# A change to a kernel

A Trainium2 kernel in raw Bass. Each change is traced through the code before it is run; then its result is given, and at the end why.

## The inputs

The reference program's inputs, by name, type and shape:

~~~text
x: float32 [32, 32, 128]
ctx_1024: float32 [32, 257, 128]
L0_xattn_wq: float32 [128, 128]
L0_xattn_bq: float32 [128]
L0_xattn_wk: float32 [128, 128]
L0_xattn_bk: float32 [128]
L0_xattn_wv: float32 [128, 128]
L0_xattn_bv: float32 [128]
L0_xattn_wo: float32 [128, 128]
L0_xattn_bo: float32 [128]
L0_attn_WA: float32 [128, 128]
L0_attn_WB: float32 [128, 128]
L0_attn_WAf: float32 [128, 128]
L0_attn_WBf: float32 [128, 128]
L0_attn_w1: float32 [1, 128]
L0_attn_w2: float32 [1, 128]
L0_attn_b: float32 [1]
L0_attn_Wc: float32 [1, 128]
L0_ffn_gate_kernel: float32 [128, 8]
L0_ffn_w0: float32 [8, 128, 512]
L0_ffn_w1: float32 [8, 128, 512]
L0_ffn_wo: float32 [8, 512, 128]
~~~

## The kernel

This version passes the check below. Parts that the changes do not touch are left out, as marked.

~~~python
from contextlib import ExitStack
import concourse.bass as bass
from concourse import mybir
F32 = mybir.dt.float32
F32R = mybir.dt.float32r
BF16 = mybir.dt.bfloat16
F16 = mybir.dt.float16
I32 = mybir.dt.int32
U32 = mybir.dt.uint32
ALU = mybir.AluOpType
ACT = mybir.ActivationFunctionType
AX = mybir.AxisListType
B, SQ, D = 32, 32, 128
SKV = 257
KEYS = 256
H, HD = 16, 8
G, J = 4, 4
TOK = B * SQ
NT = TOK // 128
BPT = 128 // SQ
# ... lines 21 to 28 left out
STORED = SLOT_TILES - LATE
TABLE_ROWS = TOPK * TOK
ROW = D + 2
EPS = 1e-5
Q_SCALE = float(HD) ** -0.5
W_Q, W_K, W_V, W_O, W_B, W_BF = (slice(n * D, (n + 1) * D) for n in range(6))
V_BQ, V_BK, V_BV, V_W1, V_W2, V_B = (slice(n, n + 1) for n in range(6))
KV_BUFS, CTX_BUFS = 4, 3
SHIFT_AHEAD = 4
# ... lines 38 to 45 stand in the diff
            return stack.enter_context(nc.sbuf_tensor(name, shape, dt))
        def sem(name):
            return stack.enter_context(nc.semaphore(name))
        x_tok = sb("x_tok", [128, NT, D])
        x1_tok = sb("x1_tok", [128, NT, D])
        x2_tok = sb("x2_tok", [128, NT, D])
        w_sb = sb("w_sb", [128, 6 * D])
        vec_sb = sb("vec_sb", [128, 6])
        row_sb = sb("row_sb", [128, 1, D])
        gate_sb = sb("gate_sb", [128, E])
        last_sb = sb("last_sb", [128, B])
        ident = sb("ident", [128, 128])
        head_block = sb("head_block", [128, H])
        head_mask = sb("head_mask", [128, J])
        scaled_mask = sb("scaled_mask", [128, J])
        head_rows = sb("head_rows", [128, J, HD])
        query_ident = sb("query_ident", [128, SQ])
        expert_no = sb("expert_no", [128, E])
        norm_tok = sb("norm_tok", [128, NT, D])
        norm_ft = sb("norm_ft", [128, TOK])
        stats = sb("stats", [128, NT, 6])
        mean_var = sb("mean_var", [128, NT, 2])
        var_eps = sb("var_eps", [128, NT])
        minus_half = sb("minus_half", [128, NT])
        rstd = sb("rstd", [128, NT])
        minus_mean = sb("minus_mean", [128, NT])
        shift = sb("shift", [128, NT])
        q_ft = sb("q_ft", [128, TOK])
        qbd_sb = [sb(f"qbd_sb{n}", [128, BPT, J, SQ]) for n in range(2)]
        last_out = sb("last_out", [128, B])
        ctx_sb = [sb(f"ctx_sb{n}", [128, BPT, KEYS]) for n in range(CTX_BUFS)]
        kv_sb = [sb(f"kv_sb{n}", [128, 2, SKV]) for n in range(KV_BUFS)]
        kv_bias = sb("kv_bias", [128, 2, KEYS])
# ... lines 79 to 82 left out
        o_masked = [sb(f"o_masked{n}", [128, J, SQ]) for n in range(2)]
        o_half = [sb(f"o_half{n}", [128, 2, SQ]) for n in range(2)]
        o_ft = sb("o_ft", [128, TOK])
        scales = sb("scales", [128, BPT * G])
        scale_rows = sb("scale_rows", [128, BPT, G, SQ])
# ... lines 88 to 90 left out
        first_ft = sb("first_ft", [128, B, SQ])
        end_ft = sb("end_ft", [128, B, SQ])
# ... lines 93 to 102 left out
        before = sb("before", [128, 128], BF16)
# ... lines 104 to 150 left out
        out_sb = norm_tok
# ... lines 152 to 154 left out
        bank = [stack.enter_context(nc.psum_tensor(f"bank{n}", [128, 512], F32)) for n in range(8)]
        s_bank = bank[0:4]
        pt_bank = bank[4:6]
        kv_bank = bank[6]
        o_bank = bank[7]
        x_in = [sem(f"x_in{n}") for n in range(2)]
        w_in, vec_in, row_in, gate_in, last_in = (
            sem(n) for n in ("w_in", "vec_in", "row_in", "gate_in", "last_in"))
        ctx_in = [sem(f"ctx_in{n}") for n in range(CTX_BUFS)]
        expert_in, table_stored = sem("expert_in"), sem("table_stored")
        slot_in = [sem(f"slot_in{n}") for n in range(SLOT_BUFS)]
        y_stored = [sem(f"y_stored{n}") for n in range(Y_BUFS)]
        plane_in = [sem(f"plane_in{n}") for n in range(2 * TOPK)]
        planes_added, sum_ready, out_done = sem("planes_added"), sem("sum_ready"), sem("out_done")
        kv_done, kv_ready, kv_bias_ready, last_key_ready, qbd_ready = (
            sem(n) for n in ("kv_done", "kv_ready", "kv_bias_ready", "last_key_ready", "qbd_ready"))
        ctx_shifted = sem("ctx_shifted")
        scores_done, max_ready, probs_ready, pt_done, pt0_ready, pt1_ready = (
            sem(n) for n in ("scores_done", "max_ready", "probs_ready", "pt_done", "pt0_ready", "pt1_ready"))
        pv_done, o_masked_ready, o_half_ready, o_added = (
            sem(n) for n in ("pv_done", "o_masked_ready", "o_half_ready", "o_added"))
        masks_ready, scales_ready, scale_rows_ready, spread_done, spread_read, att_ready = (
            sem(n) for n in ("masks_ready", "scales_ready", "scale_rows_ready", "spread_done", "spread_read", "att_ready"))
        slot_turned, slot_ft_ready, gate_half_done, up_half_done, silu_ready, hid_ready = (
            sem(n) for n in ("slot_turned", "slot_ft_ready", "gate_half_done", "up_half_done",
                             "silu_ready", "hid_ready"))
        meta_kept = sem("meta_kept")
        token_no_ready, zero_ready, planes_cleared, late_at_ready, late_spread = (
            sem(n) for n in ("token_no_ready", "zero_ready", "planes_cleared", "late_at_ready", "late_spread"))
        gate_w_ready, up_w_ready, y_done, y_ready = (
            sem(n) for n in ("gate_w_ready", "up_w_ready", "y_done", "y_ready"))
        pool_step, dve_step = sem("pool_step"), sem("dve_step")
# ... lines 187 to 192 stand in the diff
        late_ft_ready, late_q_ready, first_q_ready = sem("late_ft_ready"), sem("late_q_ready"), sem("first_q_ready")
        var_ready = sem("var_ready")
        shift_ready, rstd_ready = sem("shift_ready"), sem("rstd_ready")
        normed, norm_turned, norm_ft_ready, z_ready, edges_ready = (
            [sem(f"{name}{g}") for g in range(len(GROUPS))]
            for name in ("normed", "norm_turned", "norm_ft_ready", "z_ready", "edges_ready"))
        kl_done, kl_ready, wo_done = sem("kl_done"), sem("kl_ready"), sem("wo_done")
        mix_in, mix_ready, vectors_done, mixed_done, gamma_ready, u_x1_ready = (
            sem(n) for n in ("mix_in", "mix_ready", "vectors_done", "mixed_done", "gamma_ready", "u_x1_ready"))
        last_rows_ready = sem("last_rows_ready")
        logits_done, top_ready, top_w_ready, chosen_ready, ranks_done = (
            sem(n) for n in ("logits_done", "top_ready", "top_w_ready", "chosen_ready", "ranks_done"))
        empty_ready, twin_ready, tile_expert_ready, x2_ready = (
            sem(n) for n in ("empty_ready", "twin_ready", "tile_expert_ready", "x2_ready"))
        row_in_tile_ready, at_slot_ready, slot_row_done, slot_row_ready = (
            sem(n) for n in ("row_in_tile_ready", "at_slot_ready", "slot_row_done", "slot_row_ready"))
        first_gather_in, empty_stored = sem("first_gather_in"), sem("empty_stored")
        early_rank_ready, apart_ready = (sem(n) for n in ("early_rank_ready", "apart_ready"))
        pool_at_ready, act_at_ready = ([sem(f"{name}{n}") for n in range(EARLY)] for name in ("pool_at_ready", "act_at_ready"))
        dve_at_ready = sem("dve_at_ready")
        block = stack.enter_context(nc.Block())
        def tile(t):
            return slice(t * 128, (t + 1) * 128)
# ... lines 216 to 233 left out
        def z_batches(g):
            return z_ft[:, group_tokens(g)].rearrange("p (b q) -> p b q", q=SQ)
# ... lines 236 to 239 left out
        def late_step(b):
            i = LATE_TILES[0] + (b - 1) // 2
            if b < 1 or i >= LATE_TILES[1]:
# ... lines 243 to 247 left out
        def _(sp):
            sp.dma_start(x_tok[:, 0, :], x[tile(0), :]).then_inc(x_in[0], 16)
            sp.dma_start(vec_sb[:], vectors).then_inc(vec_in, 16)
            sp.dma_start(x_tok[:, 1:NT, :], x[128:TOK, :].rearrange("(t p) d -> p t d", p=128)).then_inc(x_in[1], 16)
# ... lines 252 to 262 left out
            for i in range(1, B // BPT):
                if i >= CTX_BUFS:
                    sp.wait_ge(kv_done, BPT * (i - CTX_BUFS + 1))
# ... lines 266 to 293 left out
        def _(pool):
# ... lines 295 to 299 left out
            def inverse_roots(nth):
                for g in range(len(GROUPS)):
                    t = group_tiles(g)
                    pool.wait_ge(var_ready, len(GROUPS) * (nth - 1) + g + 1)
                    if g < len(GROUPS) - 1:
                        own(pool.tensor_tensor(rstd[:, t], var_eps[:, t], minus_half[:, t], ALU.pow))
                        pool.tensor_tensor(shift[:, t], minus_mean[:, t], rstd[:, t], ALU.mult).then_inc(shift_ready, 1)
                    else:
                        pool.tensor_tensor(rstd[:, t], var_eps[:, t], minus_half[:, t], ALU.pow).then_inc(rstd_ready, 1)
# ... lines 309 to 315 stand in the diff
                    pool.tensor_tensor(shift[:, t], minus_mean[:, t], rstd[:, t], ALU.mult).then_inc(head_shift, 1)
            def late_normalise(i):
                pool.tensor_scalar(norm_tok[:, i, :], x_tok[:, i, :], mean_var[:, i, 0:1], rstd[:, i:i + 1],
                                   ALU.subtract, ALU.mult).then_inc(late_normed, 1)
            own(pool.memset(minus_half[:], -0.5))
            own(pool.memset(ident[:], 0.0))
            pool.affine_select(out=ident[:], in_=ident[:], compare_op=ALU.not_equal, fill=1.0, base=0,
                               pattern=[[-1, 128]], channel_multiplier=1).then_inc(consts_ready, 1)
            own(pool.memset(head_block[:], 1.0))
            own(pool.affine_select(out=head_block[:], in_=head_block[:], compare_op=ALU.is_ge, fill=0.0,
                                   base=0, pattern=[[-HD, H]], channel_multiplier=1))
            pool.affine_select(out=head_block[:], in_=head_block[:], compare_op=ALU.is_ge, fill=0.0,
                               base=HD - 1, pattern=[[HD, H]], channel_multiplier=-1).then_inc(blocks_ready, 1)
            head_inverse_roots(0)
            head_inverse_roots(1)
            def expert_constants():
                own(pool.memset(head_rows[:], 1.0))
                own(pool.affine_select(out=head_rows[:], in_=head_rows[:], compare_op=ALU.is_ge, fill=0.0,
                                       base=0, pattern=[[-SQ, J], [0, HD]], channel_multiplier=1))
                pool.affine_select(out=head_rows[:], in_=head_rows[:], compare_op=ALU.is_ge, fill=0.0,
                                   base=SQ - 1, pattern=[[SQ, J], [0, HD]], channel_multiplier=-1).then_inc(blocks_ready, 1)
                pool.iota(expert_no[:], [[1, E]], base=0, channel_multiplier=0,
                          allow_small_or_imprecise_dtypes=True).then_inc(consts_ready, 1)
# ... lines 339 to 341 left out
                pool.iota(rows_tok[:, :, :, D + 1], [[1, NT], [TOK, TOPK]], base=0, channel_multiplier=NT,
                          allow_small_or_imprecise_dtypes=True).then_inc(consts_ready, 1)
                pool.iota(token_no[:], [[1, NT], [NT, 128]], base=0, channel_multiplier=0,
                          allow_small_or_imprecise_dtypes=True).then_inc(token_no_ready, 1)
                pool.iota(tile_starts[:], [[128, E]], base=0, channel_multiplier=0,
                          allow_small_or_imprecise_dtypes=True).then_inc(consts_ready, 1)
                pool.iota(tile_no[:], [[1, SLOT_TILES]], base=0, channel_multiplier=0,
                          allow_small_or_imprecise_dtypes=True).then_inc(consts_ready, 1)
                pool.iota(row_back[:], [[-TOK, TOPK], [-128, NT]], base=TABLE_ROWS, channel_multiplier=-1,
                          allow_small_or_imprecise_dtypes=True).then_inc(consts_ready, 1)
                pool.iota(no_row[:], [[0, 1]], base=TABLE_ROWS, channel_multiplier=0).then_inc(consts_ready, 1)
                pool.iota(far_slot_nos[:], [[1, 128]], base=-FAR, channel_multiplier=0,
                          allow_small_or_imprecise_dtypes=True).then_inc(consts_ready, 1)
                pool.memset(one_col[:], 1.0).then_inc(consts_ready, 1)
                pool.iota(slot_nos[:], [[1, 128]], base=0, channel_multiplier=0,
                          allow_small_or_imprecise_dtypes=True).then_inc(consts_ready, 1)
                pool.memset(ones[:], 1.0).then_inc(consts_ready, 1)
                own(pool.memset(before[:], 1.0))
                own(pool.memset(expert_before[:], 1.0))
                pool.affine_select(out=before[:], in_=before[:], compare_op=ALU.is_gt, fill=0.0, base=0,
                                   pattern=[[1, 128]], channel_multiplier=-1).then_inc(consts_ready, 1)
                pool.affine_select(out=expert_before[:], in_=expert_before[:], compare_op=ALU.is_gt, fill=0.0,
                                   base=0, pattern=[[1, E], [-1, E]], channel_multiplier=0).then_inc(consts_ready, 1)
            def mix_constants(m):
                if m == 0:
                    pool.memset(z_ft[:], 0.0).then_inc(mix_ready, 1)
                    pool.tensor_copy(end_sb[:, 0:D], ident[:])
                    pool.tensor_copy(end_sb[:, D:D + 1], vec_sb[:, V_W2]).then_inc(mix_ready, 1)
                elif m == 1:
                    pool.memset(first_ft[:], 0.0)
                    pool.tensor_tensor(mix_sb[:, 0, 0:D], w_sb[:, W_B], ident[:], ALU.subtract).then_inc(mix_ready, 1)
# ... lines 373 to 375 left out
            def residual(i):
                pool.wait_ge(row_in, 16)
                pool.wait_ge(x_in[min(i, 1)], 16)
                pool.tensor_tensor(x1_tok[:, i, :], x_tok[:, i, :], row_sb[:, 0, :], ALU.add).then_inc(xbo_ready, 1)
            def shift_ctx(b):
# ... lines 381 to 383 left out
                pool.tensor_tensor(rows, rows, last_sb[:, b:b + 1].to_broadcast([128, KEYS]), ALU.subtract
                                   ).then_inc(ctx_shifted, 1)
            def queries(i):
                if i >= 2:
                    pool.wait_ge(scores_done, G * BPT * (i - 1))
                if i < LATE_TILES[0]:
                    pool.wait_ge(head_q_ready, 1)
                else:
                    pool.wait_ge(late_q_ready, i - LATE_TILES[0] + 1)
                shape = [128, BPT, J, SQ]
                pool.tensor_tensor(qbd_sb[i % 2][:],
                                   q_ft[:, tile(i)].rearrange("p (k q) -> p k q", q=SQ).unsqueeze(2).to_broadcast(shape),
                                   head_mask[:].unsqueeze(1).unsqueeze(3).to_broadcast(shape), ALU.mult
                                   ).then_inc(qbd_ready, 1)
            def add_heads(b):
                pool.wait_ge(o_masked_ready, b + 1)
                m, h = o_masked[b % 2], o_half[b % 2]
                pool.tensor_tensor(h[:], m[:, 0:2, :], m[:, 2:4, :], ALU.add).then_inc(o_half_ready, 1)
                pool.wait_ge(o_half_ready, b + 1)
                pool.tensor_tensor(o_ft[:, SQ * b:SQ * (b + 1)], h[:, 0, :], h[:, 1, :], ALU.add).then_inc(o_added, 1)
            def spread_scales(i):
# ... lines 405 to 408 left out
                shape = [128, k.stop * G, SQ]
                pool.tensor_tensor(scale_rows[:, k, :, :].rearrange("p k g q -> p (k g) q"),
                                   scales[:, 0:k.stop * G].unsqueeze(2).to_broadcast(shape),
                                   query_ident[:].unsqueeze(1).to_broadcast(shape), ALU.mult).then_inc(scale_rows_ready, 1)
# ... lines 413 to 416 left out
            pool.wait_ge(masks_ready, 2)
            for b in range(B + 2):
                if b + SHIFT_AHEAD < B:
                    shift_ctx(b + SHIFT_AHEAD)
                if b % BPT == 1 and b + BPT < B:
                    queries(b // BPT + 1)
                if b == B:
                    spread_scales(NT - 1)
                if b >= 2:
# ... lines 426 to 432 stand in the diff
                if b % BPT == 2 and 2 <= b // BPT < 5:
                    mix_constants(b // BPT - 2)
                if b % BPT in (0, 3) and 2 <= b // BPT < 6:
                    residual(2 * (b // BPT - 2) + b % BPT // 3)
            inverse_roots(1)
            pool.wait_ge(normed[2], 1)
            for g in range(len(GROUPS)):
                t = group_tiles(g)
                pool.wait_ge(normed[g], 1)
                pool.tensor_tensor(u_x1[:, t, :], norm_tok[:, t, :], x1_tok[:, t, :], ALU.add).then_inc(u_x1_ready, 1)
# ... lines 443 to 452 left out
            pool.wait_ge(consts_ready, 13)
# ... lines 454 to 477 left out
            for n in range(2):
# ... lines 479 to 481 left out
                pool.tensor_tensor(planes_sb[1][:, t, :], planes_sb[0][:, t, :], planes_sb[1][:, t, :], ALU.add
                                   ).then_inc(planes_added, 1)
        @block.scalar
        def _(act):
            def normalise(nth, g, src, dst):
                act.wait_ge(shift_ready, 2 * (nth - 1) + g + 1)
                for t in group(g):
                    last = act.activation(dst[:, t, :], src[:, t, :], ACT.Identity, scale=rstd[:, t:t + 1],
                                          bias=shift[:, t:t + 1])
                last.then_inc(normed[g], 1)
            def shifted_features(g):
                act.wait_ge(norm_turned[g], 1)
                act.wait_ge(mix_ready, 4)
                u = turn1_bank[g][:, group_columns(g)].rearrange("p (b q) -> p b q", q=SQ)
                act.activation(z_batches(g)[:, :, 1:SQ], u[:, :, 1:SQ], ACT.Copy).then_inc(z_ready[g], 1)
                act.activation(end_ft[:, group_batches(g), SQ - 1:SQ], u[:, :, SQ - 1:SQ], ACT.Copy)
                act.activation(first_ft[:, group_batches(g), 0:1], u[:, :, 0:1], ACT.Copy).then_inc(edges_ready[g], 1)
            def gates(g):
                act.wait_ge(mixed_done, g + 1)
                columns = mixed_bank[g][:, 0:(D + 1) * len(group(g))].rearrange("p (t c) -> p t c", c=D + 1)[:, :, D]
                act.activation(gamma[:, group_tiles(g)], columns, ACT.Sigmoid, bias=vec_sb[:, V_B]).then_inc(gamma_ready, 1)
            def features(g):
                act.wait_ge(norm_turned[g], 2)
                act.activation(norm_ft[:, group_tokens(g)], turn2_bank[g][:, group_columns(g)], ACT.Copy
                               ).then_inc(norm_ft_ready[g], 1)
            act.dma_start(w_sb[:], weights).then_inc(w_in, 16)
            act.dma_start(last_sb[:], ctx_last).then_inc(last_in, 16)
            act.dma_start(ctx_sb[0][:, 0, :], ctx_keys[:, 0, :]).then_inc(ctx_first_in, 16)
# ... lines 510 to 516 stand in the diff
                last.then_inc(head_normed[n], 1)
            def head_features(n, src):
# ... lines 519 to 525 stand in the diff
            act.activation(last_out[:], s_bank[0][:, 0:B], ACT.Identity, bias=vec_sb[:, V_BV]).then_inc(kl_ready, 1)
            def softmax(b):
                if b >= 2:
                    act.wait_ge(pt_done, 2 * (b - 1))
                for g in range(G):
                    act.wait_ge(max_ready, G * b + g + 1)
                    act.activation(p_sb[b % 2][:, g, :], s_bank[g][:, 0:SKV], ACT.Exp, bias=neg_max[b % 2][:, g:g + 1],
                                   accum_out=sums[:, b, g:g + 1]).then_inc(probs_ready, 1)
            def turned(b):
                for t in range(2):
                    act.wait_ge(pt_done, 2 * b + t + 1)
                    if b >= 2:
                        act.wait_ge(pv_done, b - 1)
                    act.activation(pt_sb[b % 2][:, t, :], pt_bank[t][:], ACT.Copy).then_inc((pt0_ready, pt1_ready)[t], 1)
            head_normalise(1)
            for b in range(B + 1):
# ... lines 542 to 548 stand in the diff
            normalise(1, 0, x1_tok, norm_tok)
            shifted_features(0)
            normalise(1, 1, x1_tok, norm_tok)
            shifted_features(1)
            gates(0)
            gates(1)
            normalise(2, 0, x2_tok, rows_tok[:, :, 0, 0:D])
            gates(2)
            features(0)
# ... lines 558 to 564 left out
            act.activation(table_loader[:], minus_half[:, 0:1], ACT.Silu)
# ... lines 566 to 594 left out
            act.wait_ge(consts_ready, 13)
# ... lines 596 to 612 left out
        def _(pe):
            def keep_clock_up(products, free_bank):
                for _ in range(products):
                    pe.matmul(free_bank[:], ident[:], w_sb[:, 0:512], start=True, stop=True)
            def turn(nth, g, src, dst):
                pe.wait_ge(normed[g], nth)
                for n, t in enumerate(group(g)):
                    last = pe.transpose(dst[:, tile(n)], src[:, t, :], ident[:])
                last.then_inc(norm_turned[g], 1)
            def keep_warm(products):
                for _ in range(products):
                    pe.matmul(bank[3][:, 0:128], ident[:], ident[:], start=True, stop=True)
            def head_turn(n, dst):
                pe.wait_ge(head_normed[n], 1)
                first = HEAD_GROUPS[n][0]
                for t in range(*HEAD_GROUPS[n]):
                    last = pe.transpose(dst[:, tile(t - first)], norm_tok[:, t, :], ident[:])
                last.then_inc(head_turned, 1)
            def head_queries(n, dst):
                pe.wait_ge(head_ft_ready, n + 1)
                t = slice(128 * HEAD_GROUPS[n][0], 128 * HEAD_GROUPS[n][1])
                pe.matmul(dst, w_sb[:, W_Q], norm_ft[:, t], start=True, stop=True).then_inc(head_q_done, 1)
            def keys_values(b):
                if b >= 1:
                    pe.wait_ge(kv_ready, b)
                i, k = b // BPT, b % BPT
                if b == 0:
                    pe.wait_ge(first_ctx_shifted, 1)
                else:
                    pe.wait_ge(ctx_shifted, b)
                ctx = ctx_sb[i % CTX_BUFS]
                pe.matmul(kv_bank[:, 0:KEYS], w_sb[:, W_K], ctx[:, k, :], start=True, stop=True)
                for t in range(2):
                    last = pe.matmul(kv_bank[:, KEYS + 128 * t:KEYS + 128 * (t + 1)], ctx[:, k, tile(t)],
# ... lines 647 to 653 stand in the diff
                else:
                    pe.wait_ge(qbd_ready, b // BPT)
                for g in range(G):
                    if b >= 1:
                        pe.wait_ge(probs_ready, G * (b - 1) + g + 1)
                    rows = slice(SQ * g, SQ * (g + 1))
                    pe.matmul(s_bank[g][:, 0:SKV], qbd_sb[b // BPT % 2][rows, b % BPT, :, :].rearrange("p j q -> p (j q)"),
                              kv_sb[b % KV_BUFS][rows, 0, :], start=True, stop=True).then_inc(scores_done, 1)
            def turn_probs(b):
                pe.wait_ge(probs_ready, G * (b + 1))
# ... lines 664 to 669 stand in the diff
            def spread(i):
                pe.wait_ge(scale_rows_ready, i + 1)
                if i == NT - 1:
                    pe.wait_ge(last_rows_ready, 1)
                for g in range(G):
                    last = pe.matmul(o_bank[SQ * g:SQ * (g + 1), 128:256], head_rows[:].rearrange("p j d -> p (j d)"),
                                     scale_rows[:, :, g, :], start=True, stop=True)
                last.then_inc(spread_done, 1)
            def weigh_values(b):
# ... lines 679 to 687 left out
                if step == "turn":
                    pe.wait_ge(late_normed, i - LATE_TILES[0] + 1)
                    pe.transpose(o_bank[:, 384:512], norm_tok[:, i, :], ident[:])
                elif step == "queries":
                    pe.wait_ge(late_ft_ready, i - LATE_TILES[0] + 1)
                    pe.matmul(o_bank[:, 384:512], w_sb[:, W_Q], norm_ft[:, tile(i)], start=True, stop=True)
                for g in range(G):
                    for t in range(2):
                        last = pe.matmul(o_bank[SQ * g:SQ * (g + 1), 0:128],
                                         kv_sb[b % KV_BUFS][:, 1, 128 * t + SQ * g:128 * t + SQ * (g + 1)],
# ... lines 698 to 706 left out
            def mix_vectors():
                pe.wait_ge(mix_in, 16)
                pe.matmul(bank[6][:, 384:385], mix_back_sb[:, 0, :], vec_sb[:, V_W1], start=True, stop=True)
                pe.matmul(bank[6][:, 385:386], mix_back_sb[:, 1, :], vec_sb[:, V_W2], start=True, stop=True
                          ).then_inc(vectors_done, 1)
            def mix(g, tiles):
                for t in tiles:
# ... lines 714 to 722 left out
                    pe.matmul(mixed(g, t)[:, D:D + 1], first_ft[:, b, :].rearrange("p b q -> p (b q)"), vec_sb[:, V_W1],
# ... lines 724 to 734 left out
            pe.wait_ge(consts_ready, 1)
# ... lines 736 to 740 left out
            head_queries(0, pt_bank[1][:, 0:128])
            keys_values(0)
# ... lines 743 to 745 left out
            keys_values(1)
            head_turn(1, o_bank)
            for b in range(B):
                if b + 1 < B:
                    scores(b + 1)
                if b + 2 < B:
                    keys_values(b + 2)
                if b == B - 1:
                    pe.wait_ge(kv_ready, B)
                    mix_vectors()
                    output_product(0)
                turn_probs(b)
# ... lines 758 to 764 stand in the diff
            spread(NT - 1)
            output_product(2)
            keep_clock_up(1, bank[5])
            turn(1, 0, norm_tok, turn1_bank[0])
            pe.wait_ge(mix_ready, 5)
            mix(0, range(0, 2))
            turn(1, 2, norm_tok, turn1_bank[2])
            turn(1, 1, norm_tok, turn1_bank[1])
            mix(0, range(2, 3))
# ... lines 774 to 785 left out
            def keep_sum(n):
                pe.matmul(bank[(4, 6)[n]][:], ident[:], x2_tok[:, half_tiles(n), :].rearrange("p t d -> p (t d)"),
# ... lines 788 to 791 left out
            pe.wait_ge(consts_ready, 13)
# ... lines 793 to 831 left out
            def turn_slots(s):
# ... lines 833 to 835 left out
                pe.transpose(bank[7][:, 0:128], slot_sb[s % SLOT_BUFS][:, 0:D], ident[:]).then_inc(slot_turned, 1)
# ... lines 837 to 893 left out
        def _(dve):
# ... lines 895 to 904 left out
            def variances(g):
                dve.wait_ge(dve_step, steps[0])
                for t in group(g):
                    last = dve.bn_aggr(mean_var[:, t, :], stats[:, t, :])
                own(last)
                t = group_tiles(g)
                if g < len(GROUPS) - 1:
                    dve.tensor_scalar(minus_mean[:, t], mean_var[:, t, 0], -1.0, None, ALU.mult)
                dve.tensor_scalar(var_eps[:, t], mean_var[:, t, 1], EPS, None, ALU.add).then_inc(var_ready, 1)
            def normalise(nth, src, dst):
                dve.wait_ge(rstd_ready, nth)
                for t in group(2):
                    last = dve.tensor_scalar(dst[:, t, :], src[:, t, :], mean_var[:, t, 0:1],
                                             rstd[:, t:t + 1], ALU.subtract, ALU.mult)
                last.then_inc(normed[2], 1)
            def shifted_features(g):
                dve.wait_ge(norm_turned[g], 1)
                dve.wait_ge(mix_ready, 4)
                u = turn1_bank[g][:, group_columns(g)].rearrange("p (b q) -> p b q", q=SQ)
                dve.tensor_copy(z_batches(g)[:, :, 1:SQ], u[:, :, 1:SQ]).then_inc(z_ready[g], 1)
                dve.tensor_copy(end_ft[:, group_batches(g), SQ - 1:SQ], u[:, :, SQ - 1:SQ])
                dve.tensor_copy(first_ft[:, group_batches(g), 0:1], u[:, :, 0:1]).then_inc(edges_ready[g], 1)
            def features(g):
                dve.wait_ge(norm_turned[g], 2)
                dve.tensor_copy(norm_ft[:, group_tokens(g)], turn2_bank[g][:, group_columns(g)]).then_inc(norm_ft_ready[g], 1)
            def head_statistics(n):
                dve.wait_ge(x_in[min(n, 1)], 16)
                group = range(*HEAD_GROUPS[n])
                for t in group:
                    last = dve.bn_stats(stats[:, t, :], x_tok[:, t, :])
                own(last)
                for t in group:
# ... lines 937 to 943 stand in the diff
                dve.wait_ge(vec_in, 16)
                dve.wait_ge(masks_ready, 3)
                dve.wait_ge(head_q_done, 1)
                shape = [128, J, SQ]
                for k in batches:
                    dve.scalar_tensor_tensor(
                        out=qbd_sb[0][:, k, :, :], in0=pt_bank[1][:, SQ * k:SQ * (k + 1)].unsqueeze(1).to_broadcast(shape),
                        scalar=vec_sb[:, V_BQ], in1=scaled_mask[:].unsqueeze(2).to_broadcast(shape),
# ... lines 952 to 963 stand in the diff
            dve.wait_ge(last_in, 16)
            dve.wait_ge(ctx_first_in, 16)
# ... lines 966 to 980 stand in the diff
                    dve.tensor_reduce(neg_max[b % 2][:, g:g + 1], s_bank[g][:, 0:SKV], AX.X, ALU.max,
                                      negate=True).then_inc(max_ready, 1)
                    if finished is not None and g == 2:
                        scale_keys(finished)
            def keys_values(b):
                dve.wait_ge(kv_done, b + 1)
                if b >= KV_BUFS:
                    dve.wait_ge(pv_done, b - KV_BUFS + 1)
                dve.tensor_tensor(kv_sb[b % KV_BUFS][:, :, 0:KEYS], kv_bank[:].rearrange("p (s k) -> p s k", s=2), kv_bias[:],
                                  ALU.add).then_inc(kv_ready, 1)
            def take_output(b):
# ... lines 992 to 997 left out
                if step == "turn":
                    dve.tensor_copy(norm_ft[:, tile(i)], o_bank[:, 384:512]).then_inc(late_ft_ready, 1)
                elif step == "queries":
                    dve.tensor_scalar(q_ft[:, tile(i)], o_bank[:, 384:512], vec_sb[:, V_BQ], Q_SCALE, ALU.add, ALU.mult
                                      ).then_inc(late_q_ready, 1)
                shape = [128, J, SQ]
                dve.tensor_tensor(o_masked[b % 2][:], o_bank[:, 0:128].rearrange("p (j q) -> p j q", q=SQ),
                                  head_mask[:].unsqueeze(2).to_broadcast(shape), ALU.mult).then_inc(o_masked_ready, 1)
# ... lines 1006 to 1011 left out
            def scale_keys(i):
                dve.wait_ge(spread_done, i + 1)
                dve.wait_ge(o_added, BPT * (i + 1))
                dve.tensor_tensor(keys_part[:], o_bank[:, 128:256], o_ft[:, tile(i)], ALU.mult).then_inc(spread_read, 1)
            def finish_tile(i):
                dve.wait_ge(spread_read, i + 1)
                dve.wait_ge(kl_ready, 1)
                shape = [128, BPT, SQ]
                dve.tensor_tensor(att_ft[:, tile(i)].rearrange("p (k q) -> p k q", q=SQ),
                                  keys_part[:].rearrange("p (k q) -> p k q", q=SQ),
                                  last_out[:, BPT * i:BPT * (i + 1)].unsqueeze(2).to_broadcast(shape), ALU.add
                                  ).then_inc(att_ready, 1)
            def spread_last():
# ... lines 1025 to 1027 left out
                shape = [128, BPT // 2 * G, SQ]
                dve.tensor_tensor(scale_rows[:, k, :, :].rearrange("p k g q -> p (k g) q"),
                                  scales[:, BPT // 2 * G:BPT * G].unsqueeze(2).to_broadcast(shape),
                                  query_ident[:].unsqueeze(1).to_broadcast(shape), ALU.mult).then_inc(last_rows_ready, 1)
            def add_residual(g):
                dve.wait_ge(xbo_ready, GROUPS[g][1])
                dve.wait_ge(wo_done, g + 1)
                part = x1_tok[:, group_tiles(g), :].rearrange("p t d -> p (t d)")
                own(dve.tensor_tensor(part, wo_bank[g][:, group_columns(g)], part, ALU.add))
            def mixed_rows(g):
                dve.wait_ge(gamma_ready, g + 1)
                dve.wait_ge(u_x1_ready, g + 1)
                for n, t in enumerate(group(g)):
                    last = dve.scalar_tensor_tensor(out=x2_tok[:, t, :], in0=mixed(g, n)[:, 0:D], scalar=gamma[:, t:t + 1],
                                                    in1=u_x1[:, t, :], op0=ALU.mult, op1=ALU.add)
# ... lines 1043 to 1050 stand in the diff
                    maxima(b, finished)
                if b + 1 < B:
# ... lines 1053 to 1059 stand in the diff
                if b == B:
                    add_residual(0)
                    dve.wait_ge(vectors_done, 1)
                    dve.tensor_copy(mix_sb[:, :, D], bank[6][:, 384:386]).then_inc(mix_ready, 1)
                if b >= BPT and b % BPT == 0:
                    scale_tile(b // BPT - 1)
                if b == B:
                    spread_last()
                elif b == B + 1:
# ... lines 1069 to 1080 left out
            normalise(1, x1_tok, norm_tok)
# ... lines 1082 to 1084 left out
            def best(g):
# ... lines 1086 to 1089 left out
                dve.tensor_tensor(top_d[:, group_tiles(g)], top[:, group_tiles(g), 0], top[:, group_tiles(g), 1],
                                  ALU.subtract).then_inc(top_ready, 1)
# ... lines 1092 to 1107 left out
            dve.wait_ge(consts_ready, 13)
# ... lines 1109 to 1113 left out
            dve.tensor_tensor(chosen[:], pick[:, 0, :, :], pick[:, 1, :, :], ALU.add).then_inc(chosen_ready, 1)
# ... lines 1115 to 1122 left out
            dve.scalar_tensor_tensor(out=early_rank[:], in0=chosen[:, :, 0:EARLY], scalar=-float(FAR), in1=rank[:, :, 0:EARLY],
                                     op0=ALU.mult, op1=ALU.add).then_inc(early_rank_ready, 1)
            squared = later(dve.tensor_tensor(square[:, :, 1:E], bank[7][:, 128:128 + E].unsqueeze(2).to_broadcast([128, E, E - 1]),
                                              tile_starts[:, 1:E].unsqueeze(1).to_broadcast([128, E, E - 1]), ALU.is_gt))
            picked = later(dve.tensor_tensor(pick_rank[:], pick[:], rank.unsqueeze(1).to_broadcast(cte), ALU.mult))
            dve.wait_ge(dve_step, squared)
            counted = later(dve.tensor_reduce(n_tiles[:], square[:, :, 1:E], AX.X, ALU.add))
            dve.wait_ge(dve_step, picked)
            ranked = later(dve.tensor_reduce(rank_of[:], pick_rank[:], AX.X, ALU.add))
            dve.wait_ge(dve_step, counted)
            squared = later(dve.tensor_tensor(square[:], n_tiles[:].unsqueeze(1).to_broadcast(ee), expert_before[:], ALU.mult))
# ... lines 1134 to 1136 left out
            placed = later(dve.tensor_reduce(first_tile[:], square[:], AX.X, ALU.add))
# ... lines 1138 to 1140 left out
            picked = later(dve.tensor_tensor(pick_rank[:], pick[:],
                                             first_tile[:].unsqueeze(1).unsqueeze(1).to_broadcast(cte), ALU.mult))
            dve.wait_ge(dve_step, ranked)
            ranked = later(dve.tensor_scalar(beyond[:], rank_tile[:], 0, -64.0, ALU.is_equal, ALU.mult))
            kept = later(dve.scalar_tensor_tensor(out=first_row[:], in0=rank_tile[:], scalar=0.0, in1=row_back[:],
                                                  op0=ALU.is_equal, op1=ALU.mult))
            dve.wait_ge(dve_step, picked)
            placed = later(dve.tensor_reduce(first_of[:], pick_rank[:], AX.X, ALU.add))
            dve.wait_ge(dve_step, ranked)
            ranked = later(dve.scalar_tensor_tensor(out=beyond[:], in0=beyond[:], scalar=float(E - 1), in1=rank_tile[:],
                                                    op0=ALU.add, op1=ALU.add))
            slotted = later(dve.scalar_tensor_tensor(out=slot_in_tile[:], in0=rank_tile[:], scalar=-128.0, in1=rank_of[:],
                                                     op0=ALU.mult, op1=ALU.add))
            dve.wait_ge(dve_step, ranked)
            placed = later(dve.tensor_tensor(slot_tile[:], first_of[:], beyond[:], ALU.add))
            dve.wait_ge(dve_step, kept)
            by_choice = row_in_tile[:].rearrange("p (c t) s -> p c t s", c=TOPK)
            dve.tensor_tensor(by_choice[:, :, :, 0:E], pick[:], first_row[:].unsqueeze(3).to_broadcast(cte), ALU.mult)
# ... lines 1159 to 1163 left out
            dve.tensor_tensor(by_choice[:, :, :, E:SLOT_TILES], in_tile[:].rearrange("p (c t) s -> p c t s", c=TOPK),
                              row_back[:].unsqueeze(3).to_broadcast(ne), ALU.mult).then_inc(row_in_tile_ready, 1)
# ... lines 1166 to 1174 left out
            dve.tensor_scalar(slot_row[:], bank[5][:, 0:SLOT_TILES], -1.0, float(TABLE_ROWS), ALU.mult, ALU.add
                              ).then_inc(slot_row_ready, 1)
            se = [1, SLOT_TILES, E]
            own(dve.scalar_tensor_tensor(out=end_tile[:], in0=first_tile[:], scalar=float(E), in1=n_tiles[:],
                                         op0=ALU.add, op1=ALU.add))
            own(dve.tensor_tensor(tile_after[:], tile_no[0:1, 0:SLOT_TILES].unsqueeze(2).to_broadcast(se),
                                  end_tile[0:1, :].unsqueeze(1).to_broadcast(se), ALU.is_ge))
            own(dve.tensor_reduce(tile_expert_f[:], tile_after[:], AX.X, ALU.add))
# ... lines 1183 to 1192 left out
            def place_late(s):
                n = s - STORED
                dve.wait_ge(meta_kept, s + 1)
                own(dve.tensor_scalar(late_token[n][:], slot_meta[:, s, 1:2], float(TOK), -float(TOK), ALU.is_ge, ALU.mult))
                own(dve.tensor_tensor(late_token[n][:], late_token[n][:], slot_meta[:, s, 1:2], ALU.add))
# ... lines 1198 to 1200 left out
            def weigh_output(s):
# ... lines 1202 to 1207 left out
                dve.tensor_scalar(y_sb[s % Y_BUFS][:], bank[5][:, 0:D], slot_meta[:, s, 0:1], None,
                                  ALU.mult).then_inc(y_ready, 1)
            dve.wait_ge(expert_in, 32 * E)
            dve.wait_ge(tile_expert_ready, 1)
            for s in range(SLOT_TILES):
# ... lines 1213 to 1215 left out
                elif EARLY < s < SLOT_TILES - 1:
# ... lines 1217 to 1223 left out
                dve.tensor_tensor(hid_ft[s % 2][:].rearrange("p c r -> p (c r)"), silu_sb[s % 2][:], bank[2 + s % 2][:],
                                  ALU.mult).then_inc(hid_ready, 1)
# ... lines 1226 to 1235 left out
            for n in range(2):
                dve.wait_ge(late_spread, 2 * (LATE - 1) + n + 1)
                dve.wait_ge(planes_added, n + 1)
                dve.tensor_tensor(out_sb[:, half_tiles(n), :].rearrange("p t d -> p (t d)"), bank[(4, 6)[n]][:],
                                  planes_sb[1][:, half_tiles(n), :].rearrange("p t d -> p (t d)"), ALU.add
                                  ).then_inc(sum_ready, 1)
def kernel(**inputs):
# ... lines 1243 to 1247 left out
    arrays = {
        "x": a["x"].reshape(TOK, D),
        "ctx_keys": ctx[:, :, 0:KEYS],
        "ctx_last": ctx[:, :, KEYS],
# ... lines 1252 to 1268 left out
    return result.results[0]["out"].reshape(B, SQ, D)
~~~

## The check

Each version is built for the chip and then run in the instruction-level simulator with its race detector on. The run must end, and the outputs must be finite and agree with the reference within bounds. A version can fail by a data race, a semaphore race, a deadlock, NaN or inf, wrong values, a read of memory that it has not written, or a refusal by the build. The simulator fills memory that was never written with NaN and refuses most reads of bytes that still belong to an earlier tile.

## Change 1, to the kernel above

~~~diff
--- before.py
+++ after.py
@@ -38,8 +38,8 @@
 EARLY = 2
 FAR = 4096
 GROUPS = ((0, 3), (3, 6), (6, 8))
-HEAD_GROUPS = ((0, 1), (1, 4), (4, 6), (6, 8))
-LATE_TILES = (4, 8)
+HEAD_GROUPS = ((0, 1), (1, 2), (2, 4), (4, 6), (6, 8))
+LATE_TILES = (2, 8)
 def build(nc, x, ctx_keys, ctx_last, weights, mix_back, vectors, rows, gate, w01, wo, out):
     with ExitStack() as stack:
         def sb(name, shape, dt=F32):
@@ -187,6 +187,7 @@
         consts_ready, xbo_ready, blocks_ready = (
             sem(n) for n in ("consts_ready", "xbo_ready", "blocks_ready"))
         ctx_first_in, first_ctx_shifted = sem("ctx_first_in"), sem("first_ctx_shifted")
+        head_root, first_keys_ready = sem("head_root"), sem("first_keys_ready")
         head_var, head_shift, late_normed, head_turned, head_ft_ready, head_q_done, head_q_ready = (
             sem(n) for n in ("head_var", "head_shift", "late_normed", "head_turned", "head_ft_ready", "head_q_done", "head_q_ready"))
         head_normed = [sem(f"head_normed{n}") for n in range(2)]
@@ -309,7 +310,9 @@
             def head_inverse_roots(n):
                 pool.wait_ge(head_var, n + 1)
                 t = slice(*HEAD_GROUPS[n])
-                if n >= 2:
+                if n == 0:
+                    pool.tensor_tensor(rstd[:, t], var_eps[:, t], minus_half[:, t], ALU.pow).then_inc(head_root, 1)
+                elif n >= 2:
                     own(pool.tensor_tensor(rstd[:, t], var_eps[:, t], minus_half[:, t], ALU.pow))
                 else:
                     own(pool.tensor_tensor(rstd[:, t], var_eps[:, t], minus_half[:, t], ALU.pow))
@@ -426,7 +429,7 @@
                     add_heads(b - 2)
                 if b % BPT == 1 and BPT < b < B:
                     spread_scales(b // BPT - 1)
-                if b in (0, 3):
+                if b in (0, 3, 6):
                     head_inverse_roots(2 + b // 3)
                 if b < 2 * (NT - LATE_TILES[0]) and b % 2 == 0:
                     late_normalise(LATE_TILES[0] + b // 2)
@@ -510,7 +513,7 @@
             act.wait_ge(pool_step, 1)
             act.activation(table_loader[:], minus_half[:, 0:1], ACT.Exp)
             def head_normalise(n):
-                act.wait_ge(head_shift, n + 1)
+                act.wait_ge(head_shift, n)
                 for t in range(*HEAD_GROUPS[n]):
                     last = act.activation(norm_tok[:, t, :], x_tok[:, t, :], ACT.Identity, scale=rstd[:, t:t + 1],
                                           bias=shift[:, t:t + 1])
@@ -519,7 +522,6 @@
                 act.wait_ge(head_turned, n + 1)
                 t = slice(128 * HEAD_GROUPS[n][0], 128 * HEAD_GROUPS[n][1])
                 act.activation(norm_ft[:, t], src, ACT.Copy).then_inc(head_ft_ready, 1)
-            head_normalise(0)
             head_features(0, pt_bank[0][:, 0:128])
             act.wait_ge(vec_in, 16)
             act.wait_ge(kl_done, 1)
@@ -542,7 +544,7 @@
                 if b < B:
                     softmax(b)
                 if b == 0:
-                    head_features(1, o_bank[:, 0:384])
+                    head_features(1, o_bank[:, 0:128])
                 if b >= 1:
                     turned(b - 1)
             act.activation(table_loader[:], minus_half[:, 0:1], ACT.Sigmoid)
@@ -647,7 +649,10 @@
                                      w_sb[:, W_V], start=True, stop=True)
                 last.then_inc(kv_done, 1)
             def scores(b):
-                pe.wait_ge(kv_ready, b + 1)
+                if b == 0:
+                    pe.wait_ge(first_keys_ready, 1)
+                else:
+                    pe.wait_ge(kv_ready, b + 1)
                 pe.wait_ge(last_key_ready, 1)
                 if b < BPT:
                     pe.wait_ge(first_q_ready, b + 1)
@@ -664,6 +669,8 @@
                 for t in range(2):
                     if b >= 1:
                         pe.wait_ge((pt0_ready, pt1_ready)[t], b)
+                    elif t == 1:
+                        pe.wait_ge(first_q_ready, BPT)
                     for g in range(G):
                         last = pe.transpose(pt_bank[t][:, tile(g)], p_sb[b % 2][:, g, tile(t)], ident[:])
                     last.then_inc(pt_done, 1)
@@ -758,7 +765,7 @@
                 if b >= 1:
                     weigh_values(b - 1)
                 else:
-                    head_queries(1, o_bank[:, 0:384])
+                    head_queries(1, o_bank[:, 0:128])
             output_product(1)
             weigh_values(B - 1)
             pe.wait_ge(o_masked_ready, B)
@@ -937,7 +944,7 @@
                     last = dve.bn_aggr(mean_var[:, t, :], stats[:, t, :])
                 own(last)
                 t = slice(*HEAD_GROUPS[n])
-                if n < 2:
+                if n == 1:
                     dve.tensor_scalar(minus_mean[:, t], mean_var[:, t, 0], -1.0, None, ALU.mult)
                 dve.tensor_scalar(var_eps[:, t], mean_var[:, t, 1], EPS, None, ALU.add).then_inc(head_var, 1)
             def first_queries(batches):
@@ -952,12 +959,23 @@
                         op0=ALU.add, op1=ALU.mult).then_inc(first_q_ready, 1)
             def head_query_rows():
                 dve.wait_ge(head_q_done, 2)
-                dve.tensor_scalar(q_ft[:, 128:512], o_bank[:, 0:384], vec_sb[:, V_BQ], Q_SCALE, ALU.add, ALU.mult
+                dve.tensor_scalar(q_ft[:, tile(1)], o_bank[:, 0:128], vec_sb[:, V_BQ], Q_SCALE, ALU.add, ALU.mult
                                   ).then_inc(head_q_ready, 1)
             own(dve.memset(kv_bias[:], 0.0))
+            dve.wait_ge(blocks_ready, 1)
+            dve.tensor_reduce(head_mask[:], head_block[:].rearrange("p (g j) -> p j g", j=J), AX.X, ALU.add
+                              ).then_inc(masks_ready, 1)
+            dve.wait_ge(consts_ready, 1)
+            dve.tensor_reduce(query_ident[:], ident[:].rearrange("p (j q) -> p q j", q=SQ), AX.X, ALU.add
+                              ).then_inc(masks_ready, 1)
+            dve.wait_ge(masks_ready, 2)
+            dve.tensor_scalar(scaled_mask[:], head_mask[:], Q_SCALE, None, ALU.mult).then_inc(masks_ready, 1)
+            head_statistics(0)
             dve.wait_ge(vec_in, 16)
             dve.tensor_scalar(kv_bias[:, 0, :], kv_bias[:, 0, :], vec_sb[:, V_BK], None, ALU.add).then_inc(kv_bias_ready, 1)
-            head_statistics(0)
+            dve.wait_ge(head_root, 1)
+            dve.tensor_scalar(norm_tok[:, 0, :], x_tok[:, 0, :], mean_var[:, 0, 0:1], rstd[:, 0:1], ALU.subtract, ALU.mult
+                              ).then_inc(head_normed[0], 1)
             for n in range(KV_BUFS):
                 last = dve.tensor_copy(kv_sb[n][:, 0, KEYS:SKV], vec_sb[:, V_BK])
             last.then_inc(last_key_ready, 1)
@@ -966,15 +984,7 @@
             dve.tensor_scalar(ctx_sb[0][:, 0, :], ctx_sb[0][:, 0, :], last_sb[:, 0:1], None, ALU.subtract
                               ).then_inc(first_ctx_shifted, 1)
             head_statistics(1)
-            dve.wait_ge(blocks_ready, 1)
-            dve.tensor_reduce(head_mask[:], head_block[:].rearrange("p (g j) -> p j g", j=J), AX.X, ALU.add
-                              ).then_inc(masks_ready, 1)
-            dve.wait_ge(consts_ready, 1)
-            dve.tensor_reduce(query_ident[:], ident[:].rearrange("p (j q) -> p q j", q=SQ), AX.X, ALU.add
-                              ).then_inc(masks_ready, 1)
-            dve.wait_ge(masks_ready, 2)
-            dve.tensor_scalar(scaled_mask[:], head_mask[:], Q_SCALE, None, ALU.mult).then_inc(masks_ready, 1)
-            first_queries(range(3))
+            first_queries(range(1))
             def maxima(b, finished=None):
                 for g in range(G):
                     dve.wait_ge(scores_done, G * b + g + 1)
@@ -1043,8 +1053,10 @@
                 last.then_inc(x2_ready, 1)
                 dve.wait_ge(x2_ready, g + 1)
             dve.wait_ge(kv_bias_ready, 1)
-            keys_values(0)
-            first_queries(range(3, BPT))
+            dve.wait_ge(kv_done, 1)
+            dve.tensor_tensor(kv_sb[0][:, 0, 0:KEYS], kv_bank[:, 0:KEYS], kv_bias[:, 0, :], ALU.add).then_inc(first_keys_ready, 1)
+            dve.tensor_tensor(kv_sb[0][:, 1, 0:KEYS], kv_bank[:, KEYS:2 * KEYS], kv_bias[:, 1, :], ALU.add).then_inc(kv_ready, 1)
+            first_queries(range(1, 2))
             for b in range(B + 2):
                 finished = b // BPT - 1 if b % BPT == 3 and BPT <= b < B else None
                 if b < B:
@@ -1053,7 +1065,9 @@
                     keys_values(b + 1)
                 if finished is not None:
                     finish_tile(finished)
-                if b in (0, 2):
+                if b == 0:
+                    first_queries(range(2, BPT))
+                if b in (0, 2, 4):
                     head_statistics(2 + b // 2)
                 elif b == 1:
                     head_query_rows()
~~~

### Trace

1. Hunks in order.
 - Constants: `HEAD_GROUPS` becomes five groups (tiles 0; 1; 2-3; 4-5; 6-7) and `LATE_TILES` becomes (2, 8).
 - Semaphores: `head_root` and `first_keys_ready` are new.
 - Pool `head_inverse_roots`: n = 0 writes only `rstd` and increments `head_root`.
 - Pool loop: roots at b = 0, 3, 6.
 - ACT: `head_normalise` waits `head_shift` n, the call for group 0 is gone, and `head_features(1)` reads `o_bank[:, 0:128]`.
 - PE: `scores(0)` waits `first_keys_ready`, `turn_probs(0)` waits `first_q_ready` 4 before bank 5, and `head_queries(1)` writes 128 columns.
 - DVE: `minus_mean` only for n = 1; `q_ft[:, tile(1)]`; mask block moved earlier; tile 0 normalised here; first keys and values split; `first_queries` in three pieces; statistics at b = 0, 2, 4.

2. Tile 0. DVE `head_statistics(0)` writes `mean_var` and `var_eps` and raises `head_var` to 1. Pool `pool.wait_ge(head_var, n + 1)` then writes `rstd[:, 0:1]` and raises `head_root`. DVE waits `dve.wait_ge(head_root, 1)` and writes `norm_tok[:, 0, :]`, raising `head_normed[0]`, on which `head_turn` waits. The `mean_var` pointer scalar was completed through `own(last)` before `var_eps`, and `x_tok[:, 0]` was awaited through `x_in[0]`. Does anything still need `shift[:, 0]` or `minus_mean[:, 0]`? The later `inverse_roots(1)` reads `minus_mean[:, 0]` after `variances` has written it, and writes `shift[:, 0]` anew. Both pointer scalars are fp32, so they share a dtype, as the Trainium skill's Vector page requires of two in one instruction. Closed.

3. Tile 1. Only n = 1 reaches the `head_shift` increment, so its final value is 1. ACT `head_normalise(1)` waits for `head_shift` 1, which matches. `minus_mean` for tile 1 is written before the `head_var` increment for n = 1. `head_normed` has two entries, and indices 0 and 1 are the ones used. A head_turned count of 2 still comes from two calls.

4. Does moving the masks close a cycle? DVE now waits `blocks_ready` 1 and `consts_ready` 1 before `head_statistics(0)`. Pool makes `ident` and `head_block` before `head_inverse_roots(0)`, its first wait on DVE in the printed code. There is no cycle. `head_mask` is complete before `scaled_mask` reads it, by `masks_ready` 2. The `own` on the `kv_bias` memset still stands before its update.

5. DVE then waits `head_root`, shifts the first context, and runs `head_statistics(1)`. Pool's second root call waits `head_var` 2, which comes from there without needing further Pool work. `first_queries(range(1))` waits `head_q_done` 1. PE gets there through `head_normed[0]` and ACT's `head_features(0)`, neither depending on group 1. Lines 736 to 740 hold the first turn and are left out. ACT's removed wait on group 0 is replaced by the PE chain through `head_turned`.

6. First keys. `kv_sb[0][:, 0, 0:KEYS]` is written from `kv_bank[:, 0:KEYS]` and raises `first_keys_ready`; then `kv_sb[0][:, 1, 0:KEYS]` raises `kv_ready` to 1. Each add has one PSUM input, `kv_bank`, and one SBUF input, `kv_bias`, so the limit of one PSUM tensor is kept. `scores(0)` reads only plane 0, and column 256 comes through `last_key_ready`.
 Can PE overwrite bank 6 while DVE still reads the value half? `keys_values(1)` waits `kv_ready` 1, attached to the second add, whose queue is strict FIFO in the Trainium skill's PSUM page; the first add has its own semaphore too. Scores write banks 0 to 3, so no same-bank access arises. Is plane 1 ordered before `weigh_values(0)`? `keys_values(1)` on PE waits `kv_ready` 1 earlier in program order. Closed.

7. Query pieces. DVE reads `pt_bank[1]` (bank 5) for k = 0, then k = 1, then in loop trip 0 for k = 2, 3; `first_q_ready` goes 1, 2, 4. `scores(1)` waits for 2, given before the loop. `turn_probs(0)` is the next PE write of bank 5 printed; for t = 1 it now waits `pe.wait_ge(first_q_ready, BPT)`, that is 4. Transposes for t = 0 go to bank 4.
 Does that wait deadlock? DVE trip 0 runs `maxima(0)` (scores 0), `keys_values(1)` (`kv_done` 2, issued before the PE loop), then the last query pieces. PE before `turn_probs(0)` needs `kv_ready` 2 for `scores(1)` and `keys_values(2)`, which comes from DVE `keys_values(1)`. None of these needs a transpose of probabilities. No cycle.
 Writing `qbd_sb[0]` k = 2, 3 while PE reads k = 0, 1 touches disjoint bytes, and `scores(2)` and `scores(3)` wait for 3 and 4. Pool's overwrite in `queries(2)` waits `scores_done` 16.

8. `o_bank` head use. `head_turn(1)` writes columns 0:128, ACT copies them to `norm_ft[:, 128:256]`, `head_queries(1)` waits `head_ft_ready` 2 and overwrites them, and DVE trip 1 reads them into `q_ft[:, 128:256]`, raising `head_q_ready`. `queries(1)` at Pool b = 1 takes the head branch because 1 < 2. The guard of `weigh_values(0)` on that read is in left-out lines 679 to 687; the read shrinks and its semaphore is unchanged.

9. Late tiles. By the printed formula, b = 1 and 2 give tile 2, b = 3 and 4 tile 3, and b = 11 and 12 tile 7. Pool `late_normalise` runs at b = 0, 2, 4, 6, 8, 10 for tiles 2 to 7. Roots for tiles 2-3 come at b = 0 before tile 2, for 4-5 at b = 3 before b = 4, and for 6-7 at b = 6 before b = 8. Each is completed by `own`. Their statistics come from DVE trips 0, 2 and 4, raising `head_var` to 3, 4, 5, which match the waits n + 1.
 `weigh_values(1)` (PE trip 2) waits `late_normed` 1 from Pool b = 0; `weigh_values(11)` waits 6 from Pool b = 10, which needs only `add_heads(8)`.

10. Is tile 2 ready in time, or does Pool stop the pipeline? `queries(2)` at Pool b = 5 waits `late_q_ready` 1, raised by DVE `take_output(2)` after `weigh_values(2)` in PE trip 3. That trip needs `qbd_ready` 1 and `ctx_shifted` 5, both from Pool b = 1. No cycle; the user, `scores(8)`, is in PE trip 7. A middle trip: `queries(4)` at b = 13 waits 3, met by `weigh_values(6)`. The last, `queries(7)` at b = 25, waits 6, met by `weigh_values(12)`.

11. Longer late use of `o_bank[:, 384:512]` now reaches b = 12. `spread` uses 128:256 and the values 0:128. Spread starts with `spread_scales(0)` at Pool b = 5, so it already overlapped the old steps, b = 1 to 8; the printed accesses at b = 9 to 12 repeat that pattern. Does a `start=True` there break a sum? PE runs the late product before the value products, and it accumulates nothing itself. `mix_constants(0)` at Pool b = 10 clears `z_ft`, whose declaration is left out; printed `norm_ft` and `q_ft` have their own allocations.

12. No printed fault survives. The riskiest access is the third `first_queries` piece reading bank 5 inside the loop, closed by `pe.wait_ge(first_q_ready, BPT)`; next is the split key write, closed by `first_keys_ready` and `kv_ready`. Residual risk lies in the left-out guards. The forecast is a pass.

Verdict before the run: it passes the check (chance of passing: 85 in 100).

### Result

The version passed the check. It also gave the right result on a Trainium2 chip.

## Why change 1 passed

A near version failed with a data race:

~~~text
PsumBankConflict: PSUM bank conflict (core 0): PE WRITE(bank5) and the earlier DVE READ(bank5) both use PSUM bank 5, partitions 0-31, and nothing orders them: the earlier instruction is DVE instruction #29 and engine PE is only synchronized with DVE instructions through #27.
[cut]
~~~

From that version to this one:

~~~diff
--- before.py
+++ after.py
@@ -670,4 +670,6 @@
                     if b >= 1:
                         pe.wait_ge((pt0_ready, pt1_ready)[t], b)
+                    elif t == 1:
+                        pe.wait_ge(first_q_ready, BPT)
                     for g in range(G):
                         last = pe.transpose(pt_bank[t][:, tile(g)], p_sb[b % 2][:, g, tile(t)], ident[:])
~~~

The easiest break is bank 5. The change moves the last two query pieces into the loop: `first_queries(range(2, BPT))` runs on DVE in trip 0, after `keys_values(1)`, and reads `pt_bank[1]`, which is bank 5. On PE, `turn_probs(0)` transposes into the same `pt_bank[1]` for t = 1. Before it, the latest DVE work that PE has waited for is `first_q_ready` 2 in `scores(1)` and `kv_ready` 2, raised by `keys_values(1)`, the instruction just before those pieces on DVE.

The added lines `elif t == 1:` and `pe.wait_ge(first_q_ready, BPT)` make PE wait for all four pieces. The near version lacks exactly these lines. Its message names PE's write and DVE's read of bank 5, with PE synchronized through #27 while the read is #29. #27 is likely `keys_values(1)` and #29 likely one of the two moved pieces; the message does not name source lines.

In the earlier kernel `first_queries(range(3, BPT))` stood before the loop, ahead of `keys_values(1)` on DVE, so the `kv_ready` wait covered it.

The rule is in the message and the Trainium skill's PSUM page: two engines on one bank and quadrant need an order between them. The new wait closes no cycle, since trip 0 of DVE needs nothing from `turn_probs(0)`.

The trace in hindsight. The forecast was right. Step 7 decided it: it found the bank 5 read in trip 0 and closed it with `pe.wait_ge(first_q_ready, BPT)`, the line the near version lacks. Step 9 says tile 7's normalise "needs only `add_heads(8)`"; false, because Pool's queue also puts `queries(3)` of b = 9 before it, which waits `scores_done` 32 and `late_q_ready` 2. Those waits close no cycle. Step 8 left the guard of `weigh_values(0)` to left-out lines, step 5 the first turn, and step 11 rested partly on the old pattern of bank 7; the pass settles these for the checker, and the chip gave the right result.

To carry over. When reads of a PSUM bank move later on one engine, past the instruction whose semaphore another engine waits on before overwriting that bank, check that the overwriting engine gets a wait counting the moved reads, and that this wait closes no cycle.
